# A change to a kernel

A Trainium2 kernel in Tile for eight cores. Each change is traced through the code before it is run; then its result is given, and at the end why.

## The inputs

From the reference program:

~~~python
kernel_name = 'mk_conv_preact_d1_conv_nchw128_1e71f8'
~~~

The reference program's inputs, by name, type and shape, before any split over the cores:

~~~text
x: bfloat16 [1, 128, 224, 224]
L0_conv_b_rel_table: bfloat16 [169, 4]
L0_conv_b_qkv_w: bfloat16 [384, 128]
L0_conv_b_proj_w: bfloat16 [128, 128]
L0_conv_b_proj_b: bfloat16 [128]
L0_conv_b_ln_g: bfloat16 [128]
L0_conv_b_ln_b: bfloat16 [128]
L0_conv_b_fc1_w: bfloat16 [512, 128]
L0_conv_b_fc1_b: bfloat16 [512]
L0_conv_b_fc2_w: bfloat16 [128, 512]
L0_conv_b_fc2_b: bfloat16 [128]
L0_conv_g_rel_table: bfloat16 [3969, 4]
L0_conv_g_qkv_w: bfloat16 [384, 128]
L0_conv_g_proj_w: bfloat16 [128, 128]
L0_conv_g_proj_b: bfloat16 [128]
L0_conv_g_ln_g: bfloat16 [128]
L0_conv_g_ln_b: bfloat16 [128]
L0_conv_g_fc1_w: bfloat16 [512, 128]
L0_conv_g_fc1_b: bfloat16 [512]
L0_conv_g_fc2_w: bfloat16 [128, 512]
L0_conv_g_fc2_b: bfloat16 [128]
~~~

## The kernel

This version passes the check below. Parts that the changes do not touch are left out, as marked.

~~~python
import numpy as np
import concourse.bass as bass
from concourse import mybir
BF = mybir.dt.bfloat16
F32 = mybir.dt.float32
AF = mybir.ActivationFunctionType
OP = mybir.AluOpType
ET = mybir.EngineType
ALL = [list(range(8))]
SQ = float(np.sqrt(32.0))
NF = 6272
SH = 25.0
LIM = 60.0
def input_shard_spec():
    return {}
def kernel(tc, ins, outs):
    nc = tc.nc
    act, vec, pool, pe, sp = nc.scalar, nc.vector, nc.gpsimd, nc.tensor, nc.sync
    pid = nc.partition_id()
    act.preload_act_table_set("natural_log_exp_and_others")
    W = {k[8:]: v for k, v in ins.items() if k != "x"}
    xf = ins["x"][:, :, :, :].rearrange("o c h w -> (o c) (h w)")
    xu = xf.rearrange("p (c u) -> p c u", u=392)
    of = outs[0][:, :, :, :].rearrange("o c h w -> (o c) (h w)")
# ... lines 25 to 39 left out
    cdat = np.concatenate([eye, eye - 1.0 / 128, np.tile(np.eye(32)[::-1], (4, 1)), np.ones((128, 32)),
# ... lines 41 to 43 left out
    Ts = nc.dram_tensor("Ts", [4 * 63 * 63], BF)
    G2 = [nc.dram_tensor(f"G2_{a}", [8, 128, 980], BF) for a in range(3)]
    KV = [nc.dram_tensor(f"KV_{a}", [8, 128, 3328], BF) for a in range(3)]
    open_pools = []
    def enter(cm):
        open_pools.append(cm)
        return cm.__enter__()
    cst = enter(tc.tile_pool(name="cst", bufs=1))
    S_pool = enter(tc.tile_pool(name="S", bufs=2, space=bass.MemoryType.PSUM))
    A_pool = enter(tc.tile_pool(name="A", bufs=2, space=bass.MemoryType.PSUM))
    M_pool = enter(tc.tile_pool(name="M", bufs=2, space=bass.MemoryType.PSUM))
    def mt():
        return M_pool.tile([128, 512], F32, name="mt")
    def at():
        return A_pool.tile([128, 512], F32, name="at")
    def st():
        return S_pool.tile([128, 2, 512], F32, name="st")
    cb = cst.tile([128, 1042], BF, name="cb")
    gr = cst.tile([128, 128], F32, name="gr")
# ... lines 63 to 67 left out
    ytp = enter(tc.tile_pool(name="ytp", bufs=1))
    wplc = tc.tile_pool(name="wpl", bufs=1)
# ... lines 70 to 72 left out
    eps5 = cst.tile([128, 1], F32, name="eps5")
    vec.memset(eps5[:], 1e-5)
    def load_w(pf, wp, q):
        wn = wp.tile([128, 3, 128], BF, name="wn" + pf)
        q.dma_start(out=wn[:], in_=W[pf + "_qkv_w"][:, :].rearrange("(j o) i -> o j i", j=3))
        pw = wp.tile([128, 128], BF, name="pw" + pf)
        q.dma_start(out=pw[:], in_=W[pf + "_proj_w"][:, :])
        f1 = wp.tile([128, 4, 128], BF, name="f1" + pf)
        q.dma_start(out=f1[:], in_=W[pf + "_fc1_w"][:, :].rearrange("(j e) i -> e j i", j=4))
        f2 = wp.tile([128, 512], BF, name="f2" + pf)
        q.dma_start(out=f2[:], in_=W[pf + "_fc2_w"][:, :])
        v = wp.tile([128, 4], BF, name="v" + pf)
        for i, n in enumerate(["_proj_b", "_ln_g", "_ln_b", "_fc2_b"]):
            q.dma_start(out=v[:, i:i + 1], in_=W[pf + n][:].rearrange("(p o) -> p o", o=1))
        b1 = wp.tile([128, 4], BF, name="b1" + pf)
        q.dma_start(out=b1[:], in_=W[pf + "_fc1_b"][:].rearrange("(j p) -> p j", j=4))
        return wn, pw, f1, f2, v, b1
    def prep(r, pf, wp, wn, pw, f1, f2, v, b1):
        ps = mt()
# ... lines 92 to 94 left out
        w4 = cst.tile([128, 4, 128], BF, name="w4" + pf)
# ... lines 96 to 98 left out
        ps = mt()
        for j in range(4):
            pe.matmul(ps[:, j * 128:(j + 1) * 128], f2[:, j * 128:(j + 1) * 128], ident, start=True, stop=True)
        w2t = wp.tile([128, 4, 128], BF, name="w2t" + pf)
        vec.tensor_copy(w2t[:], ps[:].rearrange("p (j f) -> p j f", j=4))
        yield
        ps = mt()
# ... lines 106 to 109 left out
        cbv = cst.tile([128, 1], F32, name="cbv" + pf)
        vec.tensor_copy(cbv[:], ps[:, 128:129])
        r["cb"] = cbv
        nhl = wp.tile([128, 2, 128], BF, name="nhl" + pf)
        mhl = cst.tile([128, 2, 128], BF, name="mhl" + pf)
        tf = wp.tile([128, 2, 128], F32, name="tf" + pf)
        vec.tensor_copy(tf[:, 0, :], ps[:, 0:128])
        gf = wp.tile([128, 4], F32, name="gf" + pf)
        vec.tensor_copy(gf[:], v[:])
        vec.tensor_scalar(out=tf[:, 1, :], in0=tf[:, 0, :], scalar1=gf[:, 1:2], scalar2=None, op0=OP.mult)
# ... lines 120 to 124 left out
        bc = wp.tile([128, 6, 128], BF, name="bc" + pf)
        on = wp.tile([128, 128], BF, name="on" + pf)
        vec.memset(on[:], 1.0)
        b1f = wp.tile([128, 4], F32, name="b1f" + pf)
# ... lines 129 to 137 left out
        cr = cst.tile([128, 128], F32, name="cr" + pf)
# ... lines 139 to 141 left out
    gs = cst.tile([128, 6], F32, name="gs")
# ... lines 143 to 146 left out
    one32 = cst.tile([128, 1], F32, name="one32")
    tiny = cst.tile([128, 1], F32, name="tiny")
    flg = cst.tile([128, 48], F32, name="flg")
    nbm = cst.tile([128, 1], F32, name="nbm")
    bex = cst.tile([128, 2], F32, name="bex")
    EB = [cst.tile([128, 4, 44, 32], BF, name="E1"), cst.tile([128, 4, 32, 32], BF, name="E2")]
    tn = wpl.tile([63, 63, 4], BF, name="tn")
    tt = wpl.tile([63, 4, 63], BF, name="tt")
    def load_weights():
        raww["b"] = load_w("b", wpl, act)
        act.dma_start(out=tn[:], in_=W["g_rel_table"][:, :].rearrange("(u v) h -> u v h", u=63))
        pool.tensor_copy(tt[:], tn[:].rearrange("u v h -> u h v"))
        raww["g"] = load_w("g", wpl, sp)
        sp.dma_start(out=Ts[:].rearrange("(h u v) -> u h v", h=4, u=63), in_=tt[:])
    def setup_b():
        vec.tensor_copy(one32[:], cb[:, 785:786])
        vec.memset(tiny[:], 1e-37)
        vec.memset(flg[:], 0.0)
        for _ in prep(wb, "b", wpl, *raww["b"]):
            pass
    def setup_g():
        yield from prep(wg, "g", wpl, *raww["g"])
        for nm in "qk":
            t = cst.tile([128, 2, 128], BF, name="wa" + nm)
# ... lines 171 to 176 left out
        bm = wpl.tile([63, 2], F32, name="bm")
        vec.tensor_reduce(out=bm[:, 0:1], in_=tt[:].rearrange("u h v -> u (h v)"), op=OP.max, axis=mybir.AxisListType.X)
        vec.tensor_reduce(out=bm[:, 1:2], in_=tt[:].rearrange("u h v -> u (h v)"), op=OP.min, axis=mybir.AxisListType.X)
        bmb = wpl.tile([63, 2, 128], BF, name="bmb")
# ... lines 181 to 186 left out
        vec.tensor_scalar(out=nbm[:], in0=bex[:, 0:1], scalar1=-1.0, scalar2=None, op0=OP.mult)
        yield
    def etab_load(s1r):
        raws = []
        for h in range(4):
            raw = s1r.tile([128, 60, 32], BF, name="ebraw", bufs=4)
            for r2 in range(4):
                sp.dma_start(out=raw[32 * r2:32 * r2 + 32, :, :], in_=bass.AP(Ts[:].tensor, h * 3969 + (3 - r2) * 63, [[1, 32], [63, 60], [1, 32]]))
            raws.append(raw)
        return raws
    def etab(s1r, h, raw):
        e = s1r.tile([128, 1920], BF, name="ebf", bufs=2)
        for c0 in range(0, 1920, 960):
            ps = st()
            for i in range(2):
                pe.matmul(ps[:, i, :480], flp4, raw[:].rearrange("p u j -> p (u j)")[:, c0 + 480 * i:c0 + 480 * i + 480], start=True, stop=True)
            act.activation(e[:, c0:c0 + 960].rearrange("p (i f) -> p i f", i=2), ps[:, :, :480], AF.Exp, bias=nbm[:])
            yield
        for j, (o, n) in enumerate(((half * 512, 1408), (pid * 128, 1024))):
            vec.tensor_copy(EB[j][:, h, :, :].rearrange("p u j -> p (u j)"), e[:, bass.ds(o, n)])
    def stage1(exact):
        y1c = tc.tile_pool(name="y1p", bufs=1)
        y1p = y1c.__enter__()
        Y1 = y1p.tile([128, 128, 49], BF, name="Y1")
        s1c = tc.tile_pool(name="s1", bufs=1)
        s1 = s1c.__enter__()
        s1rc = tc.tile_pool(name="s1r", bufs=3)
        s1r = s1rc.__enter__()
        xo = s1.tile([128, NF], BF, name="xo")
# ... lines 216 to 218 left out
        braw = s1.tile([128, 49, 4], BF, name="braw")
# ... lines 220 to 224 left out
        bt = s1.tile([128, 676], BF, name="bt")
        sp.dma_start(out=bt[:], in_=bass.AP(tb, 0, [[0, 128], [1, 676]]))
        if not exact:
            load_weights()
            stt = s1.tile([128, 16, vec.BN_STATS_DIM], F32, name="stt")
            for i in range(16):
                vec.bn_stats(stt[:, i, :], xo[:, i * 392:(i + 1) * 392])
            mv = s1.tile([128, 2], F32, name="mv")
            vec.bn_aggr(mv[:], stt[:])
            mine = s1.tile([128, 2], F32, name="mine")
            vec.tensor_copy(mine[:, 0:1], mv[:, 0:1])
            vec.scalar_tensor_tensor(out=mine[:, 1:2], in0=mv[:, 0:1], scalar=mv[:, 0:1], in1=mv[:, 1:2], op0=OP.mult, op1=OP.add)
            every = s1.tile([128, 8, 2], F32, name="every")
# ... lines 238 to 250 left out
        xn = s1.tile([128, NF + 512], BF, name="xn")
# ... lines 252 to 259 left out
        qT = s1.tile([128, NF + 512], BF, name="qT")
        pool.memset(qT[:, NF:], 0.0)
        kT = s1.tile([128, NF + 512], BF, name="kT")
        pool.memset(kT[:, NF:], 0.0)
        V1 = s1.tile([128, 64, 128], BF, name="V1")
        O1 = s1.tile([128, NF], BF, name="O1")
        chunks = [(i * 512, min(512, NF - i * 512)) for i in range(13)]
        def qk(c):
            c0, n = chunks[c]
            ps = mt()
            pe.matmul(ps[:, :n], wb["q"], xn[:, c0:c0 + n], start=True, stop=True)
            vec.tensor_scalar(out=qT[:, c0:c0 + n], in0=ps[:, :n], scalar1=SQ, scalar2=None, op0=OP.mult)
            ps = mt()
            pe.matmul(ps[:, :n], wb["k"], xn[:, c0:c0 + n], start=True, stop=True)
            act.copy(kT[:, c0:c0 + n], ps[:, :n])
            yield
# ... lines 276 to 290 left out
        def tail(c):
# ... lines 292 to 297 left out
            yc = s1r.tile([128, 512], BF, name="yc")
            act.activation(yc[:, :n], ps[:, :n], AF.Identity, bias=wb["cb"][:])
            sq = s1r.tile([128, 512], BF, name="sq")
# ... lines 301 to 306 left out
            rs = s1r.tile([128, 8], F32, name="rs")
# ... lines 308 to 317 left out
        Yt = ytp.tile([128, 20, 8, 49], BF, name="Yt")
        UA = 36
        NA, NB = 160 * UA, 160 * (49 - UA)
# ... lines 321 to 324 left out
        def send_a():
            for s in range(8):
                eng = (vec.tensor_copy, pool.tensor_copy)[s in (1, 4, 7)]
                eng(ysA[:, s], Y1[:, 18 * (s // 2):18 * (s // 2) + 20, 0:UA])
            with tc.collective(replica_groups=ALL, shared_outs=[yrA], sems=1) as cc:
                (s0,) = cc.sems
                cc.remote_dma_broadcast_einops(yrA, ysA.rearrange("p s c u -> p s (c u)"), remote_sem=s0, rearrange="R p S f -> S p R f")
                cc.wait_inc(s0, 16, acquire=[yrA])
# ... lines 333 to 349 left out
        if exact:
            B1 = s1.tile([128, 4, 8, 49], BF, name="B1")
            B1t = s1.tile([128, 4, 8, 49], BF, name="B1t")
# ... lines 353 to 359 left out
            for p in range(4):
                for hr in range(2):
                    av = [at(), at()]
                    sm = [mt(), mt()]
                    dm = []
                    for hp in range(2):
                        S = st()
# ... lines 367 to 375 left out
                        mx = s1r.tile([128, 16], BF, name="mx1")
                        vec.tensor_reduce(out=mx[:].rearrange("p (a i) -> p a i", a=2), in_=S[:, :, 0:392].rearrange("p a (i t) -> p a i t", t=49), op=OP.max, axis=mybir.AxisListType.X)
                        d = s1r.tile([128, 16, 49], BF, name="dm1")
                        vec.tensor_tensor(out=d[:], in0=mx[:].unsqueeze(2).to_broadcast([128, 16, 49]), in1=dl49.unsqueeze(1).to_broadcast([128, 16, 49]), op=OP.mult)
                        dm.append(d)
                    for hp in range(2):
                        S = st()
# ... lines 383 to 393 left out
                        P = s1r.tile([128, 2, 392], BF, name="P1")
                        act.activation(P[:], S[:, :, 0:392], AF.Exp)
                        for i in range(8):
                            for w in range(2):
                                for hh in range(2):
                                    h = 2 * hp + hh
                                    pe.matmul(av[w][32 * h:32 * h + 32, i * 49:(i + 1) * 49], V1[64 * w:64 * w + 49, p * 16 + hr * 8 + i, 32 * h:32 * h + 32],
                                              P[64 * w:64 * w + 49, hh, i * 49:(i + 1) * 49], start=True, stop=True, tile_position=(64 * w, 32 * h))
                        for w in range(2):
                            for hh in range(2):
                                h = 2 * hp + hh
                                pe.matmul(sm[w][32 * h:32 * h + 32, 0:392], ones[64 * w:64 * w + 49, :], P[64 * w:64 * w + 49, hh, :], start=True, stop=True,
                                          tile_position=(64 * w, 32 * h))
                    for w in range(2):
                        lr = s1r.tile([128, 392], F32, name="lr")
                        act.activation(lr[:], sm[w][:, 0:392], AF.Ln)
                        rr = s1r.tile([128, 392], F32, name="rr")
                        act.activation(rr[:], lr[:], AF.Exp, scale=-1.0)
                        dst = O1[:, p * 1568:(p + 1) * 1568].rearrange("c (t q) -> c t q", q=32)[:, :, 16 * hr + w:16 * hr + 16:2].rearrange("c t i -> c i t")
                        vec.tensor_tensor(out=dst, in0=av[w][:, 0:392].rearrange("c (i t) -> c i t", i=8),
                                          in1=rr[:].rearrange("c (i t) -> c i t", i=8), op=OP.mult)
            for c in range(13):
                for _ in tail(c):
                    pass
        else:
            bx = s1.tile([128, 2], F32, name="bx")
            vec.tensor_reduce(out=bx[:, 0:1], in_=bt[:], op=OP.max, axis=mybir.AxisListType.X)
            vec.tensor_reduce(out=bx[:, 1:2], in_=bt[:], op=OP.min, axis=mybir.AxisListType.X)
            vec.tensor_sub(flg[:, 32:33], bx[:, 0:1], bx[:, 1:2])
            nb1 = s1.tile([128, 1], F32, name="nb1")
            vec.tensor_scalar(out=nb1[:], in0=bx[:, 0:1], scalar1=-1.0, scalar2=None, op0=OP.mult)
            ps = mt()
            for w in range(2):
                pe.matmul(ps[64 * w:64 * w + 64, 0:196], flp[:, 0:64], braw[:].rearrange("p q h -> p (q h)"), start=True, stop=True, tile_position=(0, 64 * w))
            Eb = s1.tile([128, 4, 8, 49], BF, name="Eb")
            es = s1.tile([128, 196], BF, name="es")
# ... lines 430 to 432 left out
            acc = s1.tile([128, 392], F32, name="acc")
            pool.memset(acc[:], 0.0)
            Pst = {}
            def sc(n):
                p, hr, hp = n // 4, n // 2 % 2, n % 2
                S = st()
                for i in range(8):
                    if i == 4:
                        slot(n, 3)
                    for w in range(2):
                        b0 = p * 1568 + 16 * hr + 2 * i + w
# ... lines 444 to 447 left out
                P = s1r.tile([128, 2, 392], BF, name="P1", bufs=5)
# ... lines 449 to 451 left out
            def avn(n):
                p, q4 = n // 4, n % 4
                Ps = [Pst[n // 2 * 2], Pst[n // 2 * 2 + 1]]
                X = [at(), at()]
# ... lines 456 to 465 left out
                lr = s1r.tile([128, 2, 196], F32, name="lr", bufs=4)
                for w in range(2):
                    act.activation(lr[:, w, :], X[w][:, 196:392], AF.Ln, bias=tiny[:])
                rr = s1r.tile([128, 2, 196], BF, name="rr")
                act.activation(rr[:], lr[:], AF.Exp, scale=-1.0)
                for w in range(2):
                    dst = O1[:, p * 1568:(p + 1) * 1568].rearrange("c (t q) -> c t q", q=32)[:, :, 8 * q4 + w:8 * q4 + 8:2].rearrange("c t i -> c i t")
                    vec.tensor_tensor(out=dst, in0=X[w][:, 0:196].rearrange("c (i t) -> c i t", i=4),
                                      in1=rr[:, w, :].rearrange("c (i t) -> c i t", i=4), op=OP.mult)
                lf = lr[:].rearrange("p w q -> p (w q)")
                t = s1r.tile([128, 392], F32, name="lr4", bufs=2)
                pool.tensor_mul(t[:], lf, lf)
                pool.tensor_mul(t[:], t[:], t[:])
                pool.tensor_tensor(out=acc[:], in0=acc[:], in1=t[:], op=OP.add)
            jobs = []
            for c in range(4, 13):
                g0 = ((0, 1, 2, 3, 4, 5, 7, 8, 10)[c - 4])
                jobs.append([g0, (4 if c < 8 else 8 if c < 11 else 12) if g0 % 4 == 3 else g0 + 1, 1, qk(c)])
            for g in range(16):
                jobs.append([max(g - 1, 0), g + 1, 1, vg(g)])
            for c in range(13):
                b = min(c // 3, 3)
                jobs.append([4 * b + 6, 4 * b + 10, 4, tail(c)])
            jobs.append([1, 10, 7, setup_g()])
            for j in jobs:
                j.append(0.0)
            def slot(g, left):
                for j in sorted((j for j in jobs if j[0] <= g), key=lambda j: j[1]):
                    j[4] += j[2] / max((j[1] - g - 1) * 3 + left, 1)
                    while j[4] > 0.999 and j[2] > 0:
                        j[4] -= 1
                        j[2] -= 1
                        next(j[3], None)
                    if j[2] == 0:
                        for _ in j[3]:
                            pass
                        jobs.remove(j)
            with tc.manual_schedule(engines={ET.PE, ET.Activation, ET.DVE, ET.SP}):
                for c in range(4):
                    for _ in qk(c):
                        pass
                for n in range(16):
                    if n == 5:
                        raws.extend(etab_load(s1r))
                    sc(n)
                    slot(n, 2)
                    if n > 1:
                        avn(n - 2)
                    slot(n, 1)
                avn(14)
                slot(16, 1)
                avn(15)
                live = [j[3] for j in sorted(jobs, key=lambda j: j[1])]
                run, sent = [], False
                def etabs():
                    for h in range(4):
                        yield from etab(s1r, h, raws[h])
                et = etabs()
                while live or run:
                    if sent:
                        next(et, 0)
                    if not sent and len(live) + len(run) <= 4:
                        send_a()
                        sent = True
                    if live and len(run) < 3 and (sent or len(live) > 4):
                        run.append(live.pop(0))
                    run = [j for j in reversed(run) if next(j, 0) is None][::-1]
                vec.tensor_reduce(out=flg[:, 33:34], in_=acc[:], op=OP.max, axis=mybir.AxisListType.X)
                vec.tensor_scalar(out=flg[:, 33:34], in0=flg[:, 33:34], scalar1=LIM ** -3, scalar2=None, op0=OP.mult)
        if exact:
            send_a()
        send_b(() if exact else et)
        s1rc.__exit__(None, None, None)
        s1c.__exit__(None, None, None)
        y1c.__exit__(None, None, None)
        return Yt
    def stage2(exact, Yt0):
        pools2 = []
        def enter2(cm):
            pools2.append(cm)
            return cm.__enter__()
        kvp = enter2(tc.tile_pool(name="kvp", bufs=4))
        pp = enter2(tc.tile_pool(name="pp", bufs=7))
        p2 = enter2(tc.tile_pool(name="p2", bufs=1))
        kv1 = enter2(tc.tile_pool(name="kv1", bufs=2))
        rp = enter2(tc.tile_pool(name="rp", bufs=2))
        if exact:
            Wk = p2.tile([128, 47, 32], BF, name="Wk")
            Wk2 = p2.tile([128, 35, 32], BF, name="Wk2")
            Wq = p2.tile([128, 47, 32], BF, name="Wq")
            Wq2 = p2.tile([128, 35, 32], BF, name="Wq2")
            Wf = rp.tile([128, 63 * 32], BF, name="Wf", bufs=1)
# ... lines 558 to 561 left out
            Wg = rp.tile([128, 63 * 32], BF, name="Wg", bufs=1)
# ... lines 563 to 566 left out
        Yq1 = p2.tile([128, 3584], BF, name="Yq1")
        cxs = [p2.tile([128, 4, 2, 128], BF, name=f"cx{i}") for i in range(2)]
        if exact:
            for t in cxs:
                vec.memset(t[:], 0.0)
        Y0 = p2.tile([128, 7, 1024], BF, name="Y0")
# ... lines 573 to 578 left out
        vec.tensor_copy(yq1v[:, :, :, 0], yqv[:, :, :, 0])
        for b in range(1 if exact else 2, 7):
            for r in range(2):
                pool.tensor_copy(y0v[:, 16 * r:16 * r + 16, b], y0s[r][:, :, b])
        xr1 = zo1 = p2.tile([128, 128, 28], BF, name="zo1")
        O2 = p2.tile([128, 3584], BF, name="O2")
        rcv = Y0[:].rearrange("p b n -> p (b n)").rearrange("p (r f) -> p r f", r=8)
        DEL = (56, 168, 672)
# ... lines 587 to 591 left out
        def g_k(src, kt):
            for t in range(2):
                for hp in range(2):
                    ps = mt()
                    pe.matmul(ps[:], wa["k"][:, hp, :], src[:, 512 * t:512 * t + 512], start=True, stop=True)
                    if hp:
                        act.activation(kt[:, hp, t * 512:(t + 1) * 512], ps[:], AF.Identity, bias=one32[:])
                    else:
                        vec.tensor_scalar(out=kt[:, hp, t * 512:(t + 1) * 512], in0=ps[:], scalar1=one32[:], scalar2=None, op0=OP.add)
                yield
        def g_v(src, vt):
            for t in range(2):
                ps = mt()
                for j in range(4):
                    kb = 4 * t + j
                    pe.matmul(ps[:, j * 128:(j + 1) * 128], src[:, 128 * kb:128 * kb + 128], wg["v"], start=True, stop=True)
                dst, sr = vt[:, t * 4:t * 4 + 4, :], ps[:].rearrange("p (j f) -> p j f", j=4)
                if t:
                    vec.tensor_copy(dst, sr)
                else:
                    act.copy(dst, sr)
            yield
        def g_sq(kt):
            sq = rp.tile([128, 2, 1024], BF, name="ksq")
            vec.tensor_mul(sq[:], kt, kt)
            return sq
        def g_rep(kt, sq, rep):
            nb = rp.tile([128, 2, 1024], BF, name="knb")
            for t in range(2):
                for hp in range(2):
                    ps = mt()
                    pe.matmul(ps[:], blk64, sq[:, hp, t * 512:(t + 1) * 512], start=True, stop=True)
                    if hp:
                        act.copy(nb[:, hp, t * 512:(t + 1) * 512], ps[:])
                    else:
                        vec.tensor_copy(nb[:, hp, t * 512:(t + 1) * 512], ps[:])
                yield
            m = rp.tile([128, 2, 512], mybir.dt.uint16, name="kmask")
            r1 = sq[:, :, 0:512]
            vec.tensor_tensor(out=m[:], in0=nb[:, :, 0:512], in1=nb[:, :, 512:1024], op=OP.is_gt)
            vec.tensor_copy(r1, kt[:, :, 512:1024])
            yield
            vec.copy_predicated(r1, m[:], kt[:, :, 0:512])
            yield
            vec.tensor_tensor(out=nb[:, :, 0:512], in0=nb[:, :, 0:512], in1=nb[:, :, 512:1024], op=OP.max)
            yield
            src = r1
            for n, dst in ((256, sq[:, :, 512:768]), (128, rep)):
                vec.tensor_tensor(out=m[:, :, 0:n], in0=nb[:, :, 0:n], in1=nb[:, :, n:2 * n], op=OP.is_gt)
                vec.tensor_copy(dst, src[:, :, n:2 * n])
                if n > 128:
                    yield
                vec.copy_predicated(dst, m[:, :, 0:n], src[:, :, 0:n])
                yield
                if n > 128:
                    vec.tensor_tensor(out=nb[:, :, 0:n], in0=nb[:, :, 0:n], in1=nb[:, :, n:2 * n], op=OP.max)
                src = dst
            for _ in range(3):
                yield
        def g_shift(kt, rep, qa, n, qt, proj, wq):
            nb = n // 128
            cx = cxs[cxi[0] % 2]
            cxi[0] += 1
            for qb in range(0, nb, 1 if exact else 2):
                if exact:
                    mx = rp.tile([128, 4, 2], F32, name="mx2")
                    for h in range(4):
                        hp, hh = h // 2, h % 2
                        for t in range(2):
                            ps = mt()
                            for r1 in range(4):
                                o = (15 - 4 * qb - r1 + 16 * t if n == 512 else 3 - r1 + 16 * t) * 32
                                pe.matmul(ps[32 * r1:32 * r1 + 32, :], ident[32 * h:32 * h + 32, 32 * h:32 * h + 32], wq[32 * h:32 * h + 32, o:o + 512],
                                          start=True, stop=False, tile_position=(32 * h, 32 * r1))
                            pe.matmul(ps[:], qa[64 * hh:64 * hh + 64, hp, qb * 128:(qb + 1) * 128], kt[64 * hh:64 * hh + 64, hp, t * 512:(t + 1) * 512],
                                      start=False, stop=True, tile_position=(64 * hh, 0))
                            vec.tensor_reduce(out=mx[:, h, t:t + 1], in_=ps[:], op=OP.max, axis=mybir.AxisListType.X)
                    vec.tensor_tensor(out=mx[:, :, 0], in0=mx[:, :, 0], in1=mx[:, :, 1], op=OP.max)
                    vec.tensor_copy(cx[:, qb, :, 32:65:32], mx[:, :, 0].rearrange("p (a b) -> p a b", a=2))
                else:
                    nq = min(2, nb - qb)
                    pss = [mt(), mt()]
                    for i in range(nq):
                        for hp in range(2):
                            for hh in range(2):
                                o = (2 * i + hp) * 128
                                pe.matmul(pss[hh][:, o:o + 128], qa[64 * hh:64 * hh + 64, hp, (qb + i) * 128:(qb + i + 1) * 128],
                                          rep[64 * hh:64 * hh + 64, hp, :], start=True, stop=True, tile_position=(64 * hh, 0))
                    for hh in range(2):
                        vec.tensor_reduce(out=cx[:, qb:qb + nq, :, 32 + 32 * hh], in_=pss[hh][:, 0:256 * nq].rearrange("p (i a k) -> p i a k", a=2, k=128),
                                          op=OP.max, axis=mybir.AxisListType.X)
                yield
            if n == 512:
                yield
            for hp in range(2):
                if hp and n == 512:
                    yield
                ps = mt()
                for qb in range(nb):
                    pe.matmul(ps[:, qb * 128:(qb + 1) * 128], wa["q"][:, hp, :], proj(qb), start=True, stop=False)
                    pe.matmul(ps[:, qb * 128:(qb + 1) * 128], cx[:, qb, hp, :], nident, start=False, stop=True)
                act.copy(qt[:, hp, 0:n], ps[:, 0:n])
            yield
        def prep1(b):
            kt = kv1.tile([128, 2, 1024], BF, name="kt1")
            vt = kv1.tile([128, 8, 128], BF, name="vt1", bufs=3)
            qa = kv1.tile([128, 2, 512], BF, name="qa1")
            qt = kv1.tile([128, 2, 512], BF, name="qt1")
            yq = Yq1[:].rearrange("p (r j b) -> p r j b", r=16, j=32)[:, :, :, b]
            rep = kv1.tile([128, 2, 128], BF, name="rep1")
            yield from g_k(Y0[:, b, :], kt)
            if not exact:
                sq = g_sq(kt[:])
            for hp in range(2):
                ps = mt()
                pe.matmul(ps[:], wa["q"][:, hp, :], yq, start=True, stop=True)
                act.copy(qa[:, hp, :], ps[:])
            yield
            yield from g_v(Y0[:, b, :], vt)
            units1[b] = (kt, vt, qt)
            if not exact:
                yield from g_rep(kt[:], sq, rep[:])
                pass
            yield from g_shift(kt, rep, qa, 512, qt, lambda qb: yq[:, 4 * qb:4 * qb + 4, :], Wq[:].rearrange("p u j -> p (u j)") if exact else None)
        def prep1_first():
            kt = kv1.tile([128, 2, 1024], BF, name="kt1")
            vt = kv1.tile([128, 8, 128], BF, name="vt1", bufs=3)
            qa = kv1.tile([128, 2, 512], BF, name="qa1")
            qt = kv1.tile([128, 2, 512], BF, name="qt1")
            yq = yq1v[:, :, :, 0]
            rep = kv1.tile([128, 2, 128], BF, name="rep1")
            sq = rp.tile([128, 2, 1024], BF, name="ksq")
            nb = rp.tile([128, 2, 1024], BF, name="knb")
            m = rp.tile([128, 2, 512], mybir.dt.uint16, name="kmask")
            for t in range(2):
                S = st()
# ... lines 728 to 735 left out
            for t in range(2):
                for hp in range(2):
                    ps = mt() if t else at()
                    pe.matmul(ps[:], blk64, sq[:, hp, 512 * t:512 * t + 512], start=True, stop=True)
                    if t and not hp:
                        vec.tensor_copy(nb[:, hp, 512 * t:512 * t + 512], ps[:])
                    else:
                        act.copy(nb[:, hp, 512 * t:512 * t + 512], ps[:])
            S = st()
            for hp in range(2):
                pe.matmul(S[:, hp, :], wa["q"][:, hp, :], yq, start=True, stop=True)
            act.copy(qa[:], S[:])
            S = st()
            for kb in range(8):
# ... lines 750 to 752 left out
            src = kt[:]
            for n, dst in ((512, sq[:, :, 0:512]), (256, sq[:, :, 512:768]), (128, rep[:])):
                vec.tensor_tensor(out=m[:, :, 0:n], in0=nb[:, :, 0:n], in1=nb[:, :, n:2 * n], op=OP.is_gt)
                vec.tensor_copy(dst, src[:, :, n:2 * n])
                vec.copy_predicated(dst, m[:, :, 0:n], src[:, :, 0:n])
                if n > 128:
                    vec.tensor_tensor(out=nb[:, :, 0:n], in0=nb[:, :, 0:n], in1=nb[:, :, n:2 * n], op=OP.max)
                src = dst
            for r in range(2):
                act.copy(y0v[:, 16 * r:16 * r + 16, 1], y0s[r][:, :, 1])
            act.copy(yq1v[:, :, :, 1:7], yqv[:, :, :, 1:7])
            yield from g_shift(kt, rep, qa, 512, qt, lambda qb: yq[:, 4 * qb:4 * qb + 4, :], None)
        def rowload(a):
            yt = ytp.tile([128, 20, 8, 49], BF, name="Yt")
            for r in range(8):
                sp.dma_start(out=yt[:, :, r, :], in_=G2[a][r, :, :].rearrange("p (c u) -> p c u", u=49))
            xr = rp.tile([128, 128, 7], BF, name="xr2", bufs=3)
            sp.dma_start(out=xr[:], in_=xu[:, :, bass.ds(pid * 7 + (224 + 56 * a), 7)])
            rows2[a] = dict(yt=yt, xr=xr)
            yield
        def rowkv(a):
            yf = rows2[a]["yt"][:].rearrange("p c r u -> p (c r u)")
            xr = rows2[a]["xr"]
            yw = rp.tile([128, 1024], BF, name="yw2", bufs=1)
            yq = rp.tile([128, 896], BF, name="yq2", bufs=3)
            pool.tensor_copy(yw[:, 0:992].rearrange("p (r j) -> p r j", r=31),
                             yf[:, bass.ds(bk * 32 + DEL[a], 6944)].rearrange("p (r j) -> p r j", r=31)[:, :, 0:32])
            pool.tensor_copy(yw[:, 992:1024], yf[:, bass.ds(bk * 32 + (DEL[a] + 6944), 32)])
            pool.tensor_copy(yq[:].rearrange("p (r j b) -> p r j b", r=4, j=32),
                             yf[:, bass.ds(pid * 896 + DEL[a], 896)].rearrange("p (r b j) -> p r j b", r=4, b=7))
            yield
            if a < 2:
                yield from rowload(a + 1)
            kv = kvp.tile([128, 3328], BF, name="kv2")
            yield from g_k(yw[:], kv[:, 0:2048].rearrange("p (a n) -> p a n", a=2))
            yield from g_v(yw[:], kv[:, 2048:3072].rearrange("p (k f) -> p k f", k=8))
            rep = kv[:, 3072:3328].rearrange("p (a n) -> p a n", a=2)
            if exact:
                vec.memset(rep, 0.0)
            else:
                sq = g_sq(kv[:, 0:2048].rearrange("p (a n) -> p a n", a=2))
                yield from g_rep(kv[:, 0:2048].rearrange("p (a n) -> p a n", a=2), sq, rep)
            with tc.collective(replica_groups=ALL, shared_outs=[KV[a][:, :, :]], sems=1) as cc:
                (s0,) = cc.sems
                cc.remote_dma_broadcast_einops(KV[a][:, :, :], kv[:], remote_sem=s0, repeat="R p f -> S R p f")
                cc.wait_inc(s0, 16, acquire=[KV[a][:, :, :]])
            rows2[a]['yq'] = yq
            yield
        kvs = {}
        def load2(m):
            kvs[m] = kvp.tile([128, 3328], BF, name="kv2")
            pool.dma_start(out=kvs[m][:], in_=KV[m // 7][m % 7 + 1, :, :])
            yield
        def prep2(m):
            a, b = m // 7, m % 7
            kv = kvs.pop(m)
            kt = kv[:, 0:2048].rearrange("p (a n) -> p a n", a=2)
            vt = kv[:, 2048:3072].rearrange("p (k f) -> p k f", k=8)
            qa = kvp.tile([128, 2, 128], BF, name="qa2", bufs=2)
            qt = kvp.tile([128, 2, 128], BF, name="qt2")
            yq = rows2[a]["yq"][:].rearrange("p (r j b) -> p r j b", r=4, j=32)[:, :, :, b]
            ps = mt()
            for hp in range(2):
                pe.matmul(ps[:, hp * 128:(hp + 1) * 128], wa["q"][:, hp, :], yq, start=True, stop=True)
            act.copy(qa[:], ps[:, 0:256].rearrange("p (a n) -> p a n", a=2))
            wins2[m] = (kt, vt, qt)
            yield
            yield from g_shift(kt, kv[:, 3072:3328].rearrange("p (a n) -> p a n", a=2), qa, 128, qt, lambda qb: yq,
                               Wq2[:].rearrange("p u j -> p (u j)") if exact else None)
        def g_tail(Osl, rsl, n, emit):
            nj = n // 128
            ps = mt()
            pe.matmul(ps[:, :n], wg["p"], Osl, start=True, stop=False)
            pe.matmul(ps[:, :n], cmat, rsl, start=False, stop=True)
            yc = rp.tile([128, 512], BF, name="yc")
            act.activation(yc[:, :n], ps[:, :n], AF.Identity, bias=wg["cb"][:])
            sq = rp.tile([128, 512], BF, name="sq")
            vec.tensor_mul(sq[:, :n], yc[:, :n], yc[:, :n])
            yield
            yield
            pv = mt()
            for j in range(nj):
                pe.matmul(pv[:, j:j + 1], sq[:, j * 128:(j + 1) * 128], inv, start=True, stop=True)
            rs = rp.tile([128, 8], F32, name="rs")
            act.activation(rs[:, 0:nj], pv[:, 0:nj], AF.Ln, bias=eps5[:])
            act.activation(rs[:, 4:4 + nj], rs[:, 0:nj], AF.Exp, scale=-0.5)
            pz = mt()
            for j in range(nj):
                for t in range(2):
                    pe.matmul(pz[:, j * 128:(j + 1) * 128], yc[:, j * 128:(j + 1) * 128], wg["m"][:, t, :], start=(t == 0), stop=(t == 1))
            for j in range(nj):
                emit(j, pz[:, j * 128:(j + 1) * 128], rs[:, 4 + j:5 + j])
            yield
        def xrload():
            sp.dma_start(out=xr1[:], in_=xu[:, :, bass.ds(pid * 28, 28)])
            yield
        def addc():
            for c in range(0, 128, 16):
                vec.tensor_tensor(out=xr1[:, c:c + 16], in0=xr1[:, c:c + 16], in1=wg["c"][:, c:c + 16].unsqueeze(2).to_broadcast([128, 16, 28]), op=OP.add)
                yield
        def addc2():
            for a in range(3):
                xr = rows2[a]["xr"]
                vec.tensor_tensor(out=xr[:], in0=xr[:], in1=wg["c"][:].unsqueeze(2).to_broadcast([128, 128, 7]), op=OP.add)
                yield
        def tail1():
            for c in range(7):
                def emit(j, pz, rs, c=c):
                    u = c * 4 + j
                    vec.scalar_tensor_tensor(out=zo1[:, :, u], in0=pz, scalar=rs, in1=xr1[:, :, u], op0=OP.mult, op1=OP.add)
                yield from g_tail(O2[:, c * 512:(c + 1) * 512], Yq1[:, c * 512:(c + 1) * 512], 512, emit)
        def tail2(a):
            d = rows2[a]
            zo = d["zo"] = rp.tile([128, 128, 7], BF, name="zo2")
            gens = []
            for c0, n in ((0, 512), (512, 384)):
                def emit(j, pz, rs, c0=c0):
                    u = c0 // 128 + j
                    vec.scalar_tensor_tensor(out=zo[:, :, u], in0=pz, scalar=rs, in1=d["xr"][:, :, u], op0=OP.mult, op1=OP.add)
                gens.append(g_tail(d["O"][:, c0:c0 + n], d["yq"][:, c0:c0 + n], n, emit))
            while gens:
                for t in list(gens):
                    if next(t, 0) is not None:
                        gens.remove(t)
                    yield
        lands = [rcv, None]
        def osend(i):
            if i == 1:
                yl = ytp.tile([128, 20, 8, 49], BF, name="Yt")
                lands[1] = yl[:].rearrange("p c r u -> p (c r u)")[:, 0:7168].rearrange("p (r f) -> p r f", r=8)
            src = zo1[:, 32 * i:32 * i + 32, :] if i < 4 else rows2[i - 4]["zo"][:]
            land = lands[i % 2]
            with tc.collective(replica_groups=ALL, shared_outs=[land], sems=1) as cc:
                (s0,) = cc.sems
                cc.remote_dma_broadcast_einops(land, src.rearrange("p c u -> p (c u)"), remote_sem=s0, repeat="R p f -> S p R f")
                cc.wait_inc(s0, 16, acquire=[land])
            yield
        def ocopy(i):
            land = lands[i % 2]
            u, nc_ = (28, 8) if i < 4 else (7, 32)
            for q in range(4):
                asm = rp.tile([128, 1792], BF, name="asm1", bufs=3)
                eng = act.copy if i == 6 and q % 2 else vec.tensor_copy
                eng(asm[:].rearrange("p (c r u) -> p c r u", r=8, u=u), land[:, :, 224 * q:224 * q + 224].rearrange("p r (c u) -> p c r u", u=u))
                c0, u0 = (32 * i + 8 * q, 0) if i < 4 else (32 * q, 224 + 56 * (i - 4))
                sp.dma_start(out=ou[:, c0:c0 + nc_, u0:u0 + 8 * u], in_=asm[:].rearrange("p (c u) -> p c u", u=8 * u))
                yield
# ... lines 900 to 902 left out
        def emit_S(g, hp):
            ph, b, k = groups[g]
            S = st()
            kt, vt, qt = wins2[b] if ph else units1[b]
            kbs = [4 * k + 3 - j for j in range(4)] if ph else [k]
            if exact:
                wt = (Wk2 if ph else Wk)[:].rearrange("p u j -> p (u j)")
                for r2 in range(4):
                    for hh in range(2):
                        h = 2 * hp + hh
                        o = (31 - 4 * kbs[0] - r2) * 32
                        pe.matmul(S[32 * r2:32 * r2 + 32, hh, :], i4[32 * h:32 * h + 32, :], wt[32 * h:32 * h + 32, o:o + 512], start=True, stop=False,
                                  tile_position=(32 * h, 32 * r2))
            n = 512 // len(kbs)
            for j, kb in enumerate(kbs):
                for hh in range(2):
                    pe.matmul(S[:, hh, j * n:(j + 1) * n], kt[64 * hh:64 * hh + 64, hp, kb * 128:(kb + 1) * 128], qt[64 * hh:64 * hh + 64, hp, :],
                              start=not exact, stop=(not exact) or j == len(kbs) - 1, tile_position=(64 * hh, 0))
            P = pp.tile([128, 2, 512], BF, name="P2")
            act.activation(P[:], S[:], AF.Exp, bias=0.0 if exact else -SH)
            if not exact:
                o = (28 - 4 * kbs[0]) * 32
                (pool if hp and not ph else vec).tensor_tensor(out=P[:], in0=P[:], in1=EB[ph][:, 2 * hp:2 * hp + 2, :, :].rearrange("p h u j -> p h (u j)")[:, :, o:o + 512], op=OP.mult)
            state[g, hp] = P
        def emit_AV(g):
            ph, b, k = groups[g]
            Ps = [state.pop((g, 0)), state.pop((g, 1))]
            if ph == 0:
                if k == 0:
                    state["av"] = (at(), at())
                av, sm = state["av"]
                vt = units1[b][1]
                for dst, isum in ((av, 0), (sm, 1)):
                    for h in range(4):
                        pe.matmul(dst[32 * h:32 * h + 32, :], ones if isum else vt[:, k, 32 * h:32 * h + 32], Ps[h // 2][:, h % 2, :],
                                  start=(k == 0), stop=(k == 7), tile_position=(0, 32 * h))
                if k == 7:
                    lr = rp.tile([128, 512], F32, name="lr", bufs=1)
                    act.activation(lr[:], sm[:], AF.Ln, bias=tiny[:])
                    if not exact:
                        vec.tensor_reduce(out=flg[:, b:b + 1], in_=lr[:], op=OP.max, axis=mybir.AxisListType.X, apply_absolute_value=True)
                    rr = rp.tile([128, 512], BF, name="rr")
                    act.activation(rr[:], lr[:], AF.Exp, scale=-1.0)
                    vec.tensor_tensor(out=O2[:].rearrange("p (r j b) -> p r j b", r=16, j=32)[:, :, :, b],
                                      in0=av[:].rearrange("p (r j) -> p r j", r=16), in1=rr[:].rearrange("p (r j) -> p r j", r=16), op=OP.mult)
            else:
                d = rows2[b // 7]
                if b % 7 == 0 and k == 0:
                    d["O"] = rp.tile([128, 896], BF, name="O3")
                if k == 0:
                    state["av"] = at()
                av = state["av"]
                vt = wins2[b][1]
                for j in range(4):
                    kb = 4 * k + 3 - j
                    for isum in range(2):
                        for h in range(4):
                            pe.matmul(av[32 * h:32 * h + 32, isum * 128:isum * 128 + 128], ones if isum else vt[:, kb, 32 * h:32 * h + 32],
                                      Ps[h // 2][:, h % 2, j * 128:(j + 1) * 128], start=(k == 0 and j == 0 and isum == 0), stop=(k == 1 and j == 3 and isum == 1),
                                      tile_position=(0, 32 * h))
                if k == 1:
                    lr = rp.tile([128, 512], F32, name="lr", bufs=1)
                    act.activation(lr[:, 0:128], av[:, 128:256], AF.Ln, bias=tiny[:])
                    if not exact:
                        vec.tensor_reduce(out=flg[:, 7 + b:8 + b], in_=lr[:, 0:128], op=OP.max, axis=mybir.AxisListType.X, apply_absolute_value=True)
                    rr = rp.tile([128, 512], BF, name="rr")
                    act.activation(rr[:, 0:128], lr[:, 0:128], AF.Exp, scale=-1.0)
                    vec.tensor_tensor(out=d["O"][:].rearrange("p (r j b) -> p r j b", r=4, j=32)[:, :, :, b % 7],
                                      in0=av[:, 0:128].rearrange("p (r j) -> p r j", r=4), in1=rr[:, 0:128].rearrange("p (r j) -> p r j", r=4), op=OP.mult)
        jobs = []
        for b in range(1, 7):
            jobs.append([8 * (b - 1), 8 * b, 11 if exact else 21, prep1(b)])
        for a in range(3):
            jobs.append([(10, 19, 28)[a], (26, 35, 44)[a], 6 if exact else 16, rowkv(a)])
        jobs.append([2, 3, 1, rowload(0)])
        for m in range(21):
            jobs.append([52 + 2 * m if m > 3 else 44 + m, 53 + 2 * m if m > 3 else 48 + m, 1, load2(m)])
            jobs.append([54 + 2 * m, 56 + 2 * m, 3, prep2(m)])
        jobs.append([36, 37, 1, xrload()])
        jobs.append([50, 59, 8, addc()])
        jobs.append([62, 72, 3, addc2()])
        jobs.append([59, 65, 22, tail1()])
        for a in range(2):
            jobs.append([72 + 14 * a, 78 + 14 * a, 10, tail2(a)])
        for i, g in enumerate((66, 70, 75, 80, 85, 92)):
            jobs.append([g, g + 1, 1, osend(i)])
            jobs.append([g + 2, g + 6, 4, ocopy(i)])
        for j in jobs:
            j.append(0.0)
        def slot(g, left):
            for j in sorted((j for j in jobs if j[0] <= g), key=lambda j: j[1]):
                j[4] += j[2] / max((j[1] - g - 1) * 3 + left, 1)
                while j[4] > 0.999 and j[2] > 0:
                    j[4] -= 1
                    j[2] -= 1
                    next(j[3], None)
                if j[2] == 0:
                    for _ in j[3]:
                        pass
                    jobs.remove(j)
        NG = len(groups)
        with tc.manual_schedule(engines={ET.PE, ET.Activation, ET.DVE, ET.SP}):
            wps = at()
            def warm(n):
                for _ in range(n):
                    pe.matmul(wps[:], ident, cb[:, 0:512], start=True, stop=True)
            if exact:
                act.copy(yq1v[:, :, :, 1:7], yqv[:, :, :, 1:7])
            for _ in prep1(0) if exact else prep1_first():
                pass
            for g in range(NG):
                emit_S(g, 0)
                slot(g, 3)
                emit_S(g, 1)
                slot(g, 2)
                if g > 1:
                    emit_AV(g - 2)
                slot(g, 1)
            emit_AV(NG - 2)
            emit_AV(NG - 1)
            for j in jobs:
                for _ in j[3]:
                    pass
            if not exact:
                vec.tensor_reduce(out=fm[:, 0:1], in_=flg[:], op=OP.max, axis=mybir.AxisListType.X)
                with tc.collective(replica_groups=ALL, shared_outs=[fa[:]], sems=1) as cc:
                    (s0,) = cc.sems
                    cc.remote_dma_broadcast_einops(fa[:], fm[:], remote_sem=s0, repeat="R p f -> S p R f")
                    cc.wait_inc(s0, 16, acquire=[fa[:]])
            for f in (tail2(2), osend(6), ocopy(6)):
                for _ in f:
                    pass
        for cm in reversed(pools2):
            cm.__exit__(None, None, None)
    fm = cst.tile([128, 4], F32, name="fm")
    vec.memset(fm[:], 0.0)
    fa = cst.tile([128, 8, 4], F32, name="fa")
    fr = cst.tile([128, 128], BF, name="fr")
    f1 = cst.tile([128, 2], F32, name="f1")
    fi = cst.tile([1, 1], mybir.dt.int32, name="fi")
    y = stage1(False)
    wplc.__exit__(None, None, None)
    stage2(False, y)
    vec.tensor_reduce(out=f1[:, 0:1], in_=fa[:], op=OP.max, axis=mybir.AxisListType.XY)
    vec.tensor_scalar(out=f1[:, 1:2], in0=f1[:, 0:1], scalar1=LIM, scalar2=None, op0=OP.is_le)
    vec.tensor_scalar(out=fr[:], in0=ones[:, 0:1].to_broadcast([128, 128]), scalar1=f1[:, 1:2], scalar2=None, op0=OP.mult)
    ps = mt()
    pe.matmul(ps[:, 0:1], fr[:], ones[:, 0:1], start=True, stop=True)
    vec.tensor_scalar(out=fi[:], in0=ps[0:1, 0:1], scalar1=-1.0, scalar2=128.0, op0=OP.mult, op1=OP.add)
# ... lines 1052 to 1057 left out
~~~

## The check

Each version is built for the chip and then run in the instruction-level simulator with its race detector on. The run must end, and the outputs must be finite and agree with the reference within bounds. A version can fail by a data race, a semaphore race, a deadlock, NaN or inf, wrong values, a read of memory that it has not written, or a refusal by the build. The simulator fills memory that was never written with NaN and refuses most reads of bytes that still belong to an earlier tile. Tile gives a tile its slot at its first write; tiles of one tag take their slots in the order in which the code first writes them, while other ready work may be reordered; a deadlock over slots is found when the kernel is built. The race detector takes semaphore waits and drains, with what follows from them, as order. Queue order serves between TensorE's matmuls and transposes, except in the row-tile case below; on another engine it does not order a compute instruction's write after an earlier compute instruction's read, whatever the distance. It also counts as data races, when nothing orders them, two engines on one PSUM bank and 32-partition quadrant, reads included; two matmuls from different row tiles of one tiling mode into one bank and quadrant; and two Pool instructions in which different Q7 cores both read or both write the same 16 partitions, the cores being counted from each operand's start partition. A wait on an engine's compute instruction covers its earlier compute instructions. Most reads of SBUF or PSUM bytes last written under another tensor's name are refused, padding included.

## Change 1, to the kernel above

~~~diff
--- before.py
+++ after.py
@@ -598,7 +598,7 @@
                         act.activation(kt[:, hp, t * 512:(t + 1) * 512], ps[:], AF.Identity, bias=one32[:])
                     else:
                         vec.tensor_scalar(out=kt[:, hp, t * 512:(t + 1) * 512], in0=ps[:], scalar1=one32[:], scalar2=None, op0=OP.add)
-                yield
+                    yield
         def g_v(src, vt):
             for t in range(2):
                 ps = mt()
@@ -610,7 +610,7 @@
                     vec.tensor_copy(dst, sr)
                 else:
                     act.copy(dst, sr)
-            yield
+                yield
         def g_sq(kt):
             sq = rp.tile([128, 2, 1024], BF, name="ksq")
             vec.tensor_mul(sq[:], kt, kt)
@@ -625,7 +625,7 @@
                         act.copy(nb[:, hp, t * 512:(t + 1) * 512], ps[:])
                     else:
                         vec.tensor_copy(nb[:, hp, t * 512:(t + 1) * 512], ps[:])
-                yield
+                    yield
             m = rp.tile([128, 2, 512], mybir.dt.uint16, name="kmask")
             r1 = sq[:, :, 0:512]
             vec.tensor_tensor(out=m[:], in0=nb[:, :, 0:512], in1=nb[:, :, 512:1024], op=OP.is_gt)
@@ -670,16 +670,17 @@
                     vec.tensor_copy(cx[:, qb, :, 32:65:32], mx[:, :, 0].rearrange("p (a b) -> p a b", a=2))
                 else:
                     nq = min(2, nb - qb)
-                    pss = [mt(), mt()]
-                    for i in range(nq):
-                        for hp in range(2):
-                            for hh in range(2):
+                    for hh in range(2):
+                        ps = mt()
+                        for i in range(nq):
+                            for hp in range(2):
                                 o = (2 * i + hp) * 128
-                                pe.matmul(pss[hh][:, o:o + 128], qa[64 * hh:64 * hh + 64, hp, (qb + i) * 128:(qb + i + 1) * 128],
+                                pe.matmul(ps[:, o:o + 128], qa[64 * hh:64 * hh + 64, hp, (qb + i) * 128:(qb + i + 1) * 128],
                                           rep[64 * hh:64 * hh + 64, hp, :], start=True, stop=True, tile_position=(64 * hh, 0))
-                    for hh in range(2):
-                        vec.tensor_reduce(out=cx[:, qb:qb + nq, :, 32 + 32 * hh], in_=pss[hh][:, 0:256 * nq].rearrange("p (i a k) -> p i a k", a=2, k=128),
+                        vec.tensor_reduce(out=cx[:, qb:qb + nq, :, 32 + 32 * hh], in_=ps[:, 0:256 * nq].rearrange("p (i a k) -> p i a k", a=2, k=128),
                                           op=OP.max, axis=mybir.AxisListType.X)
+                        if not hh:
+                            yield
                 yield
             if n == 512:
                 yield
@@ -706,7 +707,7 @@
                 ps = mt()
                 pe.matmul(ps[:], wa["q"][:, hp, :], yq, start=True, stop=True)
                 act.copy(qa[:, hp, :], ps[:])
-            yield
+                yield
             yield from g_v(Y0[:, b, :], vt)
             units1[b] = (kt, vt, qt)
             if not exact:
@@ -836,6 +837,7 @@
             rs = rp.tile([128, 8], F32, name="rs")
             act.activation(rs[:, 0:nj], pv[:, 0:nj], AF.Ln, bias=eps5[:])
             act.activation(rs[:, 4:4 + nj], rs[:, 0:nj], AF.Exp, scale=-0.5)
+            yield
             pz = mt()
             for j in range(nj):
                 for t in range(2):
@@ -932,7 +934,9 @@
                     state["av"] = (at(), at())
                 av, sm = state["av"]
                 vt = units1[b][1]
-                for dst, isum in ((av, 0), (sm, 1)):
+                for dst, isum in ((sm, 1), (av, 0)):
+                    if not isum:
+                        yield
                     for h in range(4):
                         pe.matmul(dst[32 * h:32 * h + 32, :], ones if isum else vt[:, k, 32 * h:32 * h + 32], Ps[h // 2][:, h % 2, :],
                                   start=(k == 0), stop=(k == 7), tile_position=(0, 32 * h))
@@ -954,6 +958,8 @@
                 av = state["av"]
                 vt = wins2[b][1]
                 for j in range(4):
+                    if j == 2:
+                        yield
                     kb = 4 * k + 3 - j
                     for isum in range(2):
                         for h in range(4):
@@ -971,17 +977,17 @@
                                       in0=av[:, 0:128].rearrange("p (r j) -> p r j", r=4), in1=rr[:, 0:128].rearrange("p (r j) -> p r j", r=4), op=OP.mult)
         jobs = []
         for b in range(1, 7):
-            jobs.append([8 * (b - 1), 8 * b, 11 if exact else 21, prep1(b)])
+            jobs.append([8 * (b - 1), 8 * b, 15 if exact else 28, prep1(b)])
         for a in range(3):
-            jobs.append([(10, 19, 28)[a], (26, 35, 44)[a], 6 if exact else 16, rowkv(a)])
+            jobs.append([(10, 19, 28)[a], (26, 35, 44)[a], 22, rowkv(a)])
         jobs.append([2, 3, 1, rowload(0)])
         for m in range(21):
             jobs.append([52 + 2 * m if m > 3 else 44 + m, 53 + 2 * m if m > 3 else 48 + m, 1, load2(m)])
-            jobs.append([54 + 2 * m, 56 + 2 * m, 3, prep2(m)])
+            jobs.append([54 + 2 * m, 56 + 2 * m, 4, prep2(m)])
         jobs.append([36, 37, 1, xrload()])
         jobs.append([50, 59, 8, addc()])
         jobs.append([62, 72, 3, addc2()])
-        jobs.append([59, 65, 22, tail1()])
+        jobs.append([59, 65, 29, tail1()])
         for a in range(2):
             jobs.append([72 + 14 * a, 78 + 14 * a, 10, tail2(a)])
         for i, g in enumerate((66, 70, 75, 80, 85, 92)):
@@ -991,7 +997,7 @@
             j.append(0.0)
         def slot(g, left):
             for j in sorted((j for j in jobs if j[0] <= g), key=lambda j: j[1]):
-                j[4] += j[2] / max((j[1] - g - 1) * 3 + left, 1)
+                j[4] += j[2] / max((j[1] - g - 1) * 4 + left, 1)
                 while j[4] > 0.999 and j[2] > 0:
                     j[4] -= 1
                     j[2] -= 1
@@ -1012,14 +1018,18 @@
                 pass
             for g in range(NG):
                 emit_S(g, 0)
+                slot(g, 4)
+                emit_S(g, 1)
                 slot(g, 3)
-                emit_S(g, 1)
+                fin = emit_AV(g - 2) if g > 1 else iter(())
+                next(fin, 0)
                 slot(g, 2)
-                if g > 1:
-                    emit_AV(g - 2)
+                for _ in fin:
+                    pass
                 slot(g, 1)
-            emit_AV(NG - 2)
-            emit_AV(NG - 1)
+            for g in (NG - 2, NG - 1):
+                for _ in emit_AV(g):
+                    pass
             for j in jobs:
                 for _ in j[3]:
                     pass
~~~

### Trace

1. Hunks in order.
   - `g_k`, `g_v`, `g_rep`: a `yield` moves one loop deeper (tags `mt`, `kv2`, `kt1`, `vt1`, `knb`, `ksq`).
   - `g_shift`, non-exact: two `mt` tiles held together become one per `hh`, with a `yield` after `hh` = 0 (`cx`, `mt`).
   - `prep1`: a yield per `hp` while filling `qa`.
   - `g_tail`: a yield after `rs` and before `pz` (`rs`, `yc`).
   - `emit_AV`: becomes a generator. Phase 0 does `sm` before `av` with a yield between; phase 1 yields at `j == 2`.
   - Job counts become 15/28, 22, 4 and 29, and `slot` divides by 4 per group.
   - The main loop runs slots 4, 3, 2, 1, the last two around and after the second half of `emit_AV(g - 2)`.

2. Do the counts match the yields?
   - `g_k` gives 4 and `g_v` 2. `g_rep` gives 4 + 3 + 2 + 1 + 3 = 13. `g_shift` at n = 512 gives 4 + 1 + 1 + 1 = 7.
   - `prep1`: 4 + 2 + 2 + 13 + 7 = 28; exact, 4 + 2 + 2 + 7 = 15.
   - `rowkv`: 1 + 1 + 4 + 2 + 13 + 1 = 22, and 21 for a = 2. Exact has 9 and 8, and `next(j[3], None)` absorbs the surplus.
   - `prep2`: 1 + 2 + 1 = 4. `tail1`: 7 × 4 plus the exhausting call = 29. `tail2`: two generators × 5 = 10.
   - Any remainder is drained by `for _ in j[3]`. At g = j[1]-1 with left = 1 the divisor is 1, so each job still ends before its deadline group.

3. Does any tag have more tiles live, in code order, than it has buffers? On a fixed DVE or PE order that would be a deadlock. The suspect is `ksq`, with 2 slots, shared by `prep1` and the overlapping windows of `rowkv`.
   - In `prep1`, `sq` is written in call 5 and last used in call 18, the `copy_predicated` into `rep`.
   - 28 steps over 32 slot calls: the accumulator goes .875, then 1.778 (call 1), and so on. Call 5 falls in slot call 6 and call 18 in slot call 21. So `prep1(b)` holds it from g = 8(b-1)+1 (left 3) to 8(b-1)+5 (left 4).
   - That is 9–13, 17–21, 25–29, 33–37 and 41–45 for b = 2..6, and 1–5 for b = 1.

4. `rowkv(0)`, 22 steps over 64 slot calls from g = 10: call 1 at slot call 3 (.344 + .349 + .355), call 8 at 23, call 9 at 26, call 17 at 49, call 18 at 52.
   - Its `sq` lives in calls 9 to 18, from g = 16 (left 3) to g = 22 (left 1).
   - `rowkv(1)` is nine groups later: 25 (left 3) to 31 (left 1).
   - `rowkv(2)` has no `rowload`, so its calls are 8 to 17: 33 (left 2) to 40 (left 4).
   - No two `rowkv` spans meet and no two `prep1` spans meet, so at most two `ksq` are live. `knb` and `kmask` lie inside the same spans. The bufs=2 of `rp` suffices.

5. Other `rowkv` buffers. `yw2` has one slot: `rowkv(1)` writes it at g = 19, while `rowkv(0)` last reads it in call 8 at g = 15. `rows2[1]` is set in call 2 at slot call 6 (g = 11), before g = 19. The exact version has the same early call numbers. `Yt` (bufs=1) is reloaded only after the `yw` and `yq` copies in call 1. These close.

6. `kt1` and `qt1` (2 slots): `prep1(b)` starts at g = 8b-8, and unit b-2 is last read in `emit_S(8b-9, 1)`. `vt1` (3 slots): unit b-3 ends in the AV at g = 8b-15. Both hold.

7. `load2(m)` for m > 3 has one step in four slots: 1/4 + 1/3 + 1/2 = 1.083, so it now fires at left 2, inside `emit_AV(g - 2)`. Could the fifth `kv2` need a buffer still in use?
   - `groups` is defined in lines left out. The windows of `prep2` (54 + 2m to 56 + 2m) imply two groups per row window from 56.
   - m = 4 fires at g = 60, and window 0 ends with AV(57), drained in iteration 59. One whole iteration of margin closes it.

8. `g_shift` new form. `ps` is filled by four matmuls (two at n = 128) of one row tile and read by one `tensor_reduce` before the yield. Different row tiles get different `mt` tiles, and a reused slot waits for its earlier reader, so two row tiles never meet unordered in one bank.
   - Shapes: `256 * nq` columns split as (nq, 2, 128), and the output `cx[:, qb:qb + nq, :, 32 + 32 * hh]` is [128, nq, 2]. They agree.
   - `cx` now fills across a yield. Could another caller take the same `cxs` entry? `prep1` windows follow one another, `prep1(6)` ends by 47, and `prep2(0)` starts at 54; none overlap.

9. `emit_AV` phase 0: `(at(), at())` names `av` first, but `sm` is written first. Slots go at first write, and both earlier tiles were read in the k = 7 code traced before, so two slots suffice. No printed job in the loop calls `at()`, so nothing wedges between the halves. After the loop both names are bound for `Ln` and the multiply.

10. Phase 1: `start` holds only for k = 0, j = 0, isum = 0, once per quadrant. The PSUM page of the Trainium skill says a first-flagged matmul clears the bits of its bank and quadrants only, so `mt` and `st` matmuls run at the yield, in other banks, cannot disturb the partial sum. All AV matmuls use row 0 tiles with K = 128, so there is no row-tile conflict.

11. Generator use: the call must be driven to the end. `for _ in fin` does so before `slot(g, 1)`, and the tail loop drives NG-2 and NG-1. `P2` has 7 slots and still peaks at six (g-2, g-1, g), since AV(g-2) completes before `emit_S(g + 1, 0)`.

12. `g_tail`: `rs` and `yc` cross the new yield. `tail2` runs two generators in step: two `rs`, two `yc`, two `sq`, against bufs=2. A third user? `tail1` ends by 64, `tail2(0)` runs in 72–77, `tail2(1)` in 86–91, and `tail2(2)` after the loop. `pv` is read before the yield and `pz` is taken after it, so no `mt` is held over it.

13. Producers before consumers: O2 is complete at iteration 57 against `tail1` at 59; row `O` at 71 + 14a against 72 + 14a; `zo1` by 64 against `osend(0)` at 66; row `zo` by 77 and 91 against 85 and 92. Landing buffers: `ocopy(0)` ends by 71, before `osend(2)` at 75. All cores trace the same order of collectives.

14. No fault was found. The riskiest new access is the `ksq`/`knb` pair under longer generators; it closes through `rp` with bufs=2 and the spans of steps 3 and 4, never three at once. The remaining risk is in the left-out lines. The forecast is that the version passes.

Verdict before the run: it passes the check (chance of passing: 91 in 100).

### Result

The version passed the check.

## Why change 1 passed

A near version deadlocked:

~~~text
concourse.bass_interp.DeadlockException: Deadlock detected!
Tile yw2_13407 (needed by I-13409, InstTensorCopy from kernel.py::779) is waiting for a slot of tag 'yw2' (without tag= or offset=, a tile's tag is its name) of pool 'rp' (bufs=1); all of that tag's slots are held by yw2_12639.
If the tiles on a line above must be live at the same time, raise bufs= for their tag or give some of them another tag.
Core 0, ins I-13553, InstMatmult from kernel.py::596 deadlocked waiting for instruction I-13409, InstTensorCopy from kernel.py::779 to complete in instruction I-13553
[cut]
~~~

From that version to this one:

~~~diff
--- before.py
+++ after.py
@@ -980,5 +980,5 @@
             jobs.append([8 * (b - 1), 8 * b, 15 if exact else 28, prep1(b)])
         for a in range(3):
-            jobs.append([(10, 19, 28)[a], (26, 35, 44)[a], 9 if exact else 22, rowkv(a)])
+            jobs.append([(10, 19, 28)[a], (26, 35, 44)[a], 22, rowkv(a)])
         jobs.append([2, 3, 1, rowload(0)])
         for m in range(21):
~~~

The deciding place is `yw2`, one slot (`bufs=1`). Its copy runs on Pool, which `tc.manual_schedule` does not fix, so it may wait for the slot. PE order is fixed, so every matmul of the old `rowkv` that reads `yw` must precede the next one's first `g_k` matmul. The rule comes from the code and the message.

In the exact path those reads end in call 8. `rowkv(2)` skips `rowload`, so its first `g_k` is call 2. With 22 over 64 slots, call 2 falls on slot call 6 and call 8 on 23: `rowkv(1)` finishes these reads at g = 24 and `rowkv(2)` begins `g_k` at g = 29. The surplus `next(j[3], None)` calls do nothing.

The near version differs only by `9 if exact`. Call 2 then falls on slot call 14 (g = 31) and call 8 on 54 (g = 32). The matmul at g = 31 needs a copy whose slot is freed by a later PE instruction. That matches I-13553 waiting for I-13409 while yw2_12639 holds the slot. The message does not name the two units; by this count they are likely `rowkv(2)` and `rowkv(1)`, since `rowkv(1)` starts `g_k` at g = 24, after `rowkv(0)` ended its reads of `yw` at g = 23.

In the exact path of the kernel before the change, `rowkv(1)` finished its reads of `yw` (then in call 5) at g = 31 and `rowkv(2)` began `g_k` at g = 32.

On a chip. No chip run of this version is shown, and a pass in the simulator leaves that open.

The trace in hindsight. The forecast was right. Step 5 came closest to the deciding place: it recounts as g = 15 against g = 19 for `rowkv(0)` and `rowkv(1)`, and it covers the exact path. It leaves out the tighter pair, `rowkv(1)` and `rowkv(2)`, where the missing `rowload` brings `g_k` one call earlier; that pair also closes, 24 against 29. Step 2 saw the exact counts 9 and 8 and the harmless surplus, but not that 22 is what keeps the order. Steps 6, 7 and 13 rest on the left-out `groups`, which only step 7 says; the pass settles this for the build.

To carry over. When yields and job counts of paced generators change, compute for each single-buffer tile the slot of the previous unit's last read and the next unit's first use on a fixed-order engine, in both compiled paths, and include the unit that skips a step. A job count above the true number of yields can be what keeps that order.
